# A change to a kernel

A Trainium2 kernel in raw Bass. Each change is traced through the code before it is run; then its result is given, and at the end why.

## The inputs

From the reference program:

~~~python
kernel_name = 'mk_macaron_d1_jaxref_r8_ea4a94'
~~~

The reference program's inputs, by name, type and shape:

~~~text
L0_attn_x: float32 [4, 1024, 128]
L0_attn_w_down_q: float32 [64, 128]
L0_attn_w_down_kv: float32 [64, 128]
L0_attn_w_up_q: float32 [1024, 64]
L0_attn_w_up_k: float32 [1024, 64]
L0_attn_w_up_v: float32 [1024, 64]
L0_attn_w_out: float32 [128, 1024]
L0_attn_ln_scale: float32 [128]
L0_attn_ln_bias: float32 [128]
L0_ffn_Wg: float32 [8, 128, 128]
L0_ffn_Wu: float32 [8, 128, 128]
L0_ffn_Wd: float32 [8, 128, 128]
L0_ffn_Wr: float32 [128, 8]
L0_ffn_temperature: float32 [1]
~~~

## The kernel

This version passes the check below. Parts that the changes do not touch are left out, as marked.

~~~python
from contextlib import ExitStack
import numpy as np
import concourse.bass as bass
from concourse import mybir
F32 = mybir.dt.float32
F16 = mybir.dt.float16
ALU = mybir.AluOpType
ACT = mybir.ActivationFunctionType
AX = mybir.AxisListType
B, S, D = 4, 1024, 128
H, DH = 16, 64
E, I = 8, 128
P = 128
T = B * S
NT = T // P
NQ = T // 512
TB = S // P
PAIRS = H // 2
UNITS = B * PAIRS
# ... lines 20 to 35 left out
def build(nc, x, wg, wu, wd, wr, temp, wdq, wdkv, wup_in, wuv, wo, lns, lnb, rope, out):
    with ExitStack() as ctx:
        def sb(name, shape, dt=F32):
            return ctx.enter_context(nc.sbuf_tensor(name, shape, dt))
        def sem(name):
            return ctx.enter_context(nc.semaphore(name))
        ps = ctx.enter_context(nc.psum_tensor("ps", [P, 8, 512], F32))
        xg = sb("xg", [P, B + 2, TB, D])
        xs = xg[:, 1:B + 1].rearrange("p b t d -> p (b t) d")
        ident = sb("ident", [P, P])
# ... lines 46 to 53 left out
        GT = (B + 2) * TB
# ... lines 55 to 57 left out
        rstd, nmr, rstd2, rr, nmrr, rstd_1 = (
            sb(n, [P, GT]) for n in ("rstd", "minus_mean_rstd", "rstd2", "rstd_both", "minus_mean_both", "rstd_plus_1"))
        in_sbuf = sb("chain_temporaries", [P, 8, GT])
        in_psum = ps[:, 4, 0:8 * GT].rearrange("p (c n) -> p c n", c=8)
        cq_t, ckv_t = xt_hi, xt_lo
        CV = 2 * DH + 1
        cv_all = sb("cv_all", [P, NT, CV], F16)
# ... lines 65 to 67 left out
        wdn = sb("w_down_twice", [P, 2, 2, DH])
        lnsb = sb("lnsb", [P, 2])
# ... lines 70 to 72 left out
        area_at = [0]
        def carve(n, dt=F32):
            words = n if dt is F32 else n // 2
            a = area[:, area_at[0]:area_at[0] + words]
            area_at[0] += words
            assert area_at[0] <= big, area_at
            return a if dt is F32 else a.bitcast(dt)
        FFN_WORDS, RING = 9 * 1024, 4
        area_at[0] = FFN_WORDS
# ... lines 82 to 96 left out
        split = [(st_r, wr_hi[:], wr_lo[:])] + [(st[n], *(t[:].rearrange("p e i -> p (e i)") for t in w_ffn[n]))
# ... lines 98 to 179 left out
        def chain(v, s, base):
            at = [0]
            def link(make, back=1):
                done = base + (at[0] + 1 - back)
# ... lines 184 to 188 left out
        def norm(v, g, groups, s_chain, base, s_done, home, twice=False):
            link, at = chain(v, s_chain, base)
            at_g = slice(g * TB, (g + groups) * TB)
            rt, nm, rt2, both, nmb, plus1, md = (t[:, at_g] for t in (rstd, nmr, rstd2, rr, nmrr, rstd_1, m_dif))
# ... lines 193 to 225 left out
        area_at[0] = 0
        qk = {n: carve(4 * S, F16).rearrange("p (u h n) -> p u h n", u=2, h=2) for n in ("Q1", "K1")}
        here, area_at[0] = area_at[0], big - (2 * 2 * S + TB * P)
# ... lines 229 to 242 left out
        area_at[0] = here
        p32_even = carve(2 * 1024).rearrange("p (s n) -> p s n", s=2)
# ... lines 245 to 249 left out
        rc = carve(4 * 512).rearrange("p (s c n) -> p s c n", s=2, c=2)
        r_hi = carve(12 * 512, F16).rearrange("p (b c n) -> p b c n", b=3, c=2)
        r_lo = carve(12 * 512, F16).rearrange("p (b c n) -> p b c n", b=3, c=2)
        cxt_hi = carve(S, F16).rearrange("p (t n) -> p t n", t=TB)
        cxt_lo = carve(S, F16).rearrange("p (t n) -> p t n", t=TB)
# ... lines 255 to 258 left out
        s_mf, s_mr = sem("misc_filled"), sem("misc_read")
        s_rc, s_rh, s_rl = sem("rotated_sum"), sem("rotated_hi"), sem("rotated_lo")
        s_sq, s_sk = ([[sem(f"{n}_stacked_{k}_{hd}") for hd in range(2)] for k in range(2)] for n in "qk")
        s_mm, s_mmz, s_mrow = sem("max_columns_done"), sem("max_columns_zeroed"), sem("max_row_stored")
        s_s, s_e32, s_e16, s_ea = sem("scores"), sem("exp_f32"), sem("exp_hi"), sem("exp_f32_in_place")
        s_pd, s_pp = sem("p_lo_dve"), sem("p_lo_pool")
        s_pv, s_rs, s_cx = sem("pv"), sem("row_sums_inverted"), sem("context")
        s_oh = sem("context_T_hi")
        def ffn(name):
# ... lines 268 to 283 left out
            first = name == "f1"
# ... lines 285 to 297 left out
            ROUTE_LINKS = 25
# ... lines 299 to 301 left out
            with nc.Block() as block:
                @block.sync
                def _(sp):
                    o_v = out.rearrange("(n p) d -> p n d", p=P)
                    def weights_to_all(i, t, k):
                        if k % E == 0:
                            sp.wait_ge(s_wo[k // E], 16 * (t + 1))
                        if i >= RING:
                            sp.wait_ge(s_gw, i - (RING - 1))
                        row = w_out[t, k // E, k % E, :].unsqueeze(0)
                        sp.dma_start(w_all[:, i % RING, :], row.broadcast_to([P, 512])).then_inc(s_wa[i % RING], 16)
                    def rows_out(t, a):
                        sp.wait_ge(s_wt, 2 * t + (a + 1))
                        sp.dma_start(w_out[t, a], w_rows[0:E, t % 2, a, :]).then_inc(s_wo[a], 16)
                    def write_out(n0, n1, added):
                        sp.wait_ge(s_y, added)
                        sp.dma_start(o_v[:, n0:n1, :], xs[:, n0:n1, :]).then_inc(s_out, 16)
                    def turn(t, last):
                        for k in range(16):
                            weights_to_all(t * 16 + k, t, k)
                            if not last and k >= 14:
                                rows_out(t + 1, k - 14)
                            if not first and t > 0 and k == 8:
                                write_out(TB * (t - 1), TB * t, 2 * t + 1)
                    if first:
                        load_sync(sp)
                    rows_out(0, 0)
                    rows_out(0, 1)
                    turns(turn)
                    if first:
                        sp.wait_ge(s_rope, 16)
                    else:
                        write_out(TB * (B - 1), TB * (B - 1) + 4, 2 * B)
                        write_out(TB * (B - 1) + 4, TB * B, 2 * B + 1)
                        sp.wait_ge(s_out, (B + 1) * 16)
                @block.tensor
                def _(pe):
                    def transpose(p, a):
                        pe.wait_ge(s_xn, 2 * p + (a + 1))
                        if a == 1:
                            pe.wait_ge(s_xlo, 2 * p + 1)
                        elif p > 0:
                            pe.wait_ge(s_y, 2 * p - 1)
                        for j in range(4):
                            last = nc.tensor.transpose(ps[:, 7, P * j:P * j + P], xn[:, a, j, :], ident[:])
                        last.then_inc(s_xT, 1)
                    def router(p):
                        pe.wait_ge(s_xlo, 2 * p + 2)
                        for j in range(TB):
                            cols = bass.ds(p * S + P * j, P)
# ... lines 352 to 365 left out
                    def gate_up(i, t, k):
                        e, b = k % E, k % 2
                        cols = bass.ds(t * S + 512 * (k // E), 512)
# ... lines 369 to 422 left out
                def _(act):
                    def normed(p, a):
                        act.wait_ge(s_rstd, min(p + 1, 3))
                        if p > 0:
                            act.wait_ge(s_xT, 2 * p + (a - 1))
                        for j in range(4):
                            n = 4 * a + j
                            xj = xg[:, bass.ds(p + 1, 1), n, :].rearrange("p b d -> p (b d)")
                            at_n = bass.ds((p + 1) * TB + n, 1)
                            last = nc.scalar.activation(xn[:, a, j, :], xj, ACT.Identity, scale=rstd[:, at_n], bias=nmr[:, at_n])
                        last.then_inc(s_xn, 1)
# ... lines 434 to 436 left out
                    def tanh_z(p):
                        act.wait_ge(s_zr, p + 1)
                        nc.scalar.activation(th, z, ACT.Tanh, scale=0.5).then_inc(s_th, 1)
                    def tanh_dist(p):
                        act.wait_ge(s_th, p + 1)
                        th_ = th.rearrange("p t e -> p (t e)")
                        for m, width in enumerate((0.1, 0.3)):
                            nc.scalar.activation(t01[:, m], th_, ACT.Tanh, scale=0.5 * 0.5 / width,
                                                 bias=tanh_bias[:, m:m + 1]).then_inc(s_tt, 1)
                        act.wait_ge(s_tt, 2 * p + 2)
                        nc.scalar.activation(abs01, t01, ACT.Abs, scale=0.5).then_inc(s_ex, 1)
                    def rows(p, a):
                        act.wait_ge(s_wr, 2 * p + (a + 1))
                        nc.scalar.copy(w_rows[0:E, p % 2, a, :], ps[0:E, 6, :]).then_inc(s_wt, 1)
                    def silu(i, t, k):
# ... lines 452 to 454 left out
                        nc.scalar.activation(gate[:, k % 2, :], ps[:, k % 2, :], ACT.Silu).then_inc(s_si, 1)
# ... lines 456 to 490 left out
                def _(pool):
                    def turn(t, last):
                        for k in range(16):
                            i = t * 16 + k
                            pool.wait_ge(s_si, i + 1)
                            pool.wait_ge(s_wa[i % RING], 16 * (i // RING + 1))
                            if i >= 2:
                                pool.wait_ge(s_hw, i - 1)
                            nc.gpsimd.tensor_tensor(gw[:, k % 2, :], gate[:, k % 2, :], w_all[:, i % RING, :],
                                                    ALU.mult).then_inc(s_gw, 1)
                            if first and k == 11:
                                up_low(pool, t)
                    if first:
                        identities(pool)
                    if first:
                        low_halves(pool)
                    turns(turn)
                @block.vector
                def _(v):
                    def lo(p, a):
                        v.wait_ge(s_xhi, 2 * p + (a + 1))
                        cols = bass.ds(p * S + 512 * a, 512)
                        nc.vector.tensor_tensor(xt_lo[:, cols], ps[:, 7, :], xt_hi[:, cols], ALU.subtract).then_inc(s_xlo, 1)
                    def logits(p):
                        v.wait_ge(s_z, p + 1)
                        nc.vector.tensor_scalar(z, ps[:, 7, 0:TB * E].rearrange("p (t e) -> p t e", e=E), rtemp[:, 0:1],
                                                None, ALU.mult).then_inc(s_zr, 1)
# ... lines 518 to 521 left out
                    def route(p):
                        link, at = chain(v, s_rc, p * ROUTE_LINKS)
# ... lines 524 to 527 left out
                        parts = []
                        def do(make, back=1):
                            parts.append(lambda: link(make, back))
                        parts.append(lambda: v.wait_ge(s_ex, p + 1))
# ... lines 532 to 534 left out
                        parts.append(lambda: v.wait_ge(s_zr, p + 1))
# ... lines 536 to 557 left out
                        def normalized():
                            assert at[0] == ROUTE_LINKS, at
                            v.wait_ge(s_rc, p * ROUTE_LINKS + ROUTE_LINKS)
                            tt(w, w, wide(r7), ALU.mult).then_inc(s_routed, 1)
                        return parts + [normalized]
                    def add_y(t, a):
# ... lines 564 to 566 left out
                        nc.vector.scalar_tensor_tensor(xq, y_, 0.5, xq, ALU.mult, ALU.add).then_inc(s_y, 1)
                    def turn(t, last):
# ... lines 569 to 572 left out
                        if not last:
                            between[3].append(lambda: lo(t + 1, 0))
                            between[5].append(lambda: lo(t + 1, 1))
                            after_[6].append(lambda: logits(t + 1))
                            jobs = [(route(t + 1), {k: 8 for k in range(7, 11)})]
                            if t == 0:
                                jobs.append((norm(v, 3, 2, s_ch, norm_at[0], s_rstd, in_psum)[0],
                                             {0: 4, 2: 4, 3: 4, 4: 4, 5: 4, 11: 5, 12: 5, 13: 5, 14: 5}))
                            for parts, n_after in jobs:
                                for k in range(16):
                                    for _ in range(n_after.get(k, 0)):
# ... lines 584 to 591 stand in the diff
                                after_[k] = []
                                if k == 1:
                                    after_[k].append(others.pop(0))
                                while mine or others:
                                    for some in (others, mine):
                                        if some:
                                            after_[k].append(some.pop(0))
                            assert not parts
                        if first and last:
                            for k in range(13):
                                after_[2 + k].append(lambda k=k: clear(v, k))
                        for k in range(16):
# ... lines 604 to 609 left out
                            nc.vector.tensor_tensor(hw[:, b, :], gw[:, b, :], ps[:, 2 + b, :], ALU.mult).then_inc(s_hw, 1)
# ... lines 611 to 615 left out
                    parts, at_ = norm(v, 1, 1, s_ch, 0, s_rstd, in_psum)
# ... lines 617 to 626 left out
                    nc.vector.memset(ps[:, 7, :], 0.0).then_inc(s_y0, 1)
# ... lines 628 to 630 left out
                    norm_parts, at_ = norm(v, 2, 1, s_ch, at_, s_rstd, in_psum)
# ... lines 632 to 635 left out
                    norm_parts = norm_parts[TB:]
                    while norm_parts or route_parts:
                        for parts in (route_parts, norm_parts):
                            if parts:
                                parts.pop(0)()
                    if first:
                        latent_out_low(v)
                        for c in (2, 3):
                            v.wait_ge(s_x[c], 16)
                    v.wait_ge(s_y0, 1)
                    turns(turn)
# ... lines 647 to 743 stand in the diff
        def tiles(kind, off, hd, *span):
            return [(kind, off, hd, i) for i in range(*span)]
# ... lines 746 to 757 stand in the diff
        def items(s, left):
            u = UNITS - 1 - left
            return [i for i in plan[s] if (2 * u + i[1] < CHUNKS if i[0] == "R" else i[1] <= left)]
        def read_by(item, left):
            return [i for s in range(STEPS) for i in items(s, left)].index(item) + 1
        def buffer_of(c):
            return ((c // 4) % 2, 2)[(c // 2) % 2], slice(512 * (c % 2), 512 * (c % 2) + 512)
        def rotation_read(c):
            if c < 7:
# ... lines 767 to 778 left out
        with nc.Block() as block:
            @block.tensor
            def _(pe):
                def misc(item, u, k, n, par, ot_read=None):
                    kind, off, hd, i = item
                    w, slot = u + off, (k + off) % 2
                    bank = ps[:, 6 + par, :]
                    if n >= 2:
                        pe.wait_ge(s_mr, n - 1)
# ... lines 788 to 793 stand in the diff
                        nc.tensor.matmul(bank, wup[:, which, 0, j0:j0 + P], src, start=True, stop=False)
                        last = nc.tensor.matmul(bank, wup[:, which, 1, j0:j0 + P], src, start=False, stop=True)
                    elif kind == "A":
                        if i == 0:
                            pe.wait_ge(s_sq[slot][hd], (w // 2 + 1) * 48)
                            pe.wait_ge(s_sk[slot][hd], (w // 2 + 1) * 48)
                        qt, kh = i // 2, i % 2
                        last = nc.tensor.matmul(bank, qk["Q1"][:, slot, hd, P * qt:P * qt + P],
                                                qk["K1"][:, slot, hd, 512 * kh:512 * kh + 512], start=True, stop=True)
                    elif kind == "M":
                        pe.wait_ge(s_mm, w * 2 + (hd + 1))
# ... lines 805 to 809 left out
                    else:
                        pe.wait_ge(s_oh, u * 2 + (i + 1))
                        pe.wait_ge(s_mr, ot_read[i])
# ... lines 813 to 818 left out
                def scores(u, k, s, kk):
                    hd, qh, kt = s // 8, (s // 4) % 2, 2 * (s % 4) + kk
                    if s % 8 == 0 and kk == 0:
                        pe.wait_ge(s_mrow, (u * 2 + (hd + 2)) * 16)
                    o = ps[:, 2 * (s % 2) + kk, :]
                    keys, qs = slice(P * kt, P * kt + P), slice(512 * qh, 512 * qh + 512)
                    nc.tensor.matmul(o, qk["K1"][:, k, hd, keys], qk["Q1"][:, k, hd, qs], start=True, stop=False)
                    return nc.tensor.matmul(o, qk["K2"][:, k, hd, keys], qk["Q2"][:, k, hd, qs], start=False, stop=True)
                def pv(u, k, s, kk):
                    kt = 2 * (s % 4) + kk
                    g = u * STEPS + s
                    latents = cv_all[:, (u // PAIRS) * TB + kt, :]
                    if kk == 0:
                        if s % 4 == 0:
                            pe.wait_ge(s_cx, u * 4 + (s // 4 + 1))
                        if g % 2 == 1:
                            pe.wait_ge(s_pd, (g + 1) // 2)
                        pe.wait_ge(s_pp, g + 1)
                    for j in range(4):
                        c = 512 * kk + P * j
                        o = ps[:, 4 + (s // 4) % 2, (DH + 1) * j:(DH + 1) * (j + 1)]
                        first = kt == 0 and j == 0
                        nc.tensor.matmul(o, p_hi[:, s % 4, c:c + P], latents[:, 0:DH + 1], start=first, stop=False,
                                         skip_group_check=True)
                        nc.tensor.matmul(o[:, 0:DH], p_hi[:, s % 4, c:c + P], latents[:, DH + 1:CV], start=False,
                                         stop=False, skip_group_check=True)
# ... lines 845 to 891 stand in the diff
                for m, item in enumerate(after):
                    misc(item, UNITS, 0, n + m, (n + m) % 2, [n + 1, n + 2])
            @block.vector
            def _(v):
                def misc(item, u, k, n, par):
                    kind, off, hd, i = item
                    w = u + off
                    bank = ps[:, 6 + par, :]
                    v.wait_ge(s_mf, n + 1)
                    if kind == "R":
# ... lines 902 to 906 left out
                        nc.vector.tensor_tensor(rb[:, c % 2, 1 - i, :], bank, sin, ALU.mult).then_inc(s_mr, 1)
                    elif kind == "A":
                        qt, kh = i // 2, i % 2
                        nc.vector.tensor_reduce(mx[:, hd, kh, qt:qt + 1], bank, AX.X, ALU.max).then_inc(s_mr, 1)
                        if i == 15:
                            v.wait_ge(s_mr, n + 1)
                            nc.vector.tensor_reduce(mm[:, hd, 0:8], mx[:, hd].rearrange("p k q -> p q k"), AX.X,
                                                    ALU.max).then_inc(s_mm, 1)
                    elif kind == "M":
                        if w > 0:
                            v.wait_ge(s_mrow, (w * 2 + hd) * 16)
# ... lines 918 to 970 stand in the diff
                    act.wait_ge(s_s, g + 1)
                    if g > 3:
                        act.wait_ge(s_pv, g - 3)
                    sc = ps[:, 2 * (s % 2):2 * (s % 2) + 2, :].rearrange("p b n -> p (b n)")
                    nc.scalar.activation(p_hi[:, s % 4, :], sc, ACT.Exp, scale=0.125).then_inc(s_e16, 1)
                    if s % 2 == 0:
                        nc.scalar.activation(p32_even[:, (s // 2) % 2, :], sc, ACT.Exp, scale=0.125).then_inc(s_e32, 1)
                    else:
                        nc.scalar.activation(p32_odd[:, (s // 2) % 2, :], ps[:, 3, :], ACT.Exp, scale=0.125).then_inc(s_e32, 1)
                        act.wait_ge(s_e16, g + 1)
                        nc.scalar.activation(ps[:, 2, :], ps[:, 2, :], ACT.Exp, scale=0.125).then_inc(s_ea, 1)
                def rot_hi(c):
                    act.wait_ge(s_rc, 2 * (c + 1))
                    group, kind = c // 4, (c // 2) % 2
                    if kind == 0 and group >= 2:
                        for done in s_sq[0] + s_sq[1]:
                            act.wait_ge(done, (group - 1) * 48)
                    if kind == 1 and group >= 1:
                        for done in s_sk[0] + s_sk[1]:
# ... lines 990 to 998 stand in the diff
                        if s + 1 < STEPS or left >= 1:
                            exps(u * STEPS + (s + 1), (s + 1) % STEPS)
                        if s in CASTS and 2 * u + CASTS[s] < CHUNKS:
                            rot_hi(2 * u + CASTS[s])
                run_units(prologue, unit)
            @block.gpsimd
            def _(pool):
                def low(g, s):
                    pool.wait_ge(s_e32, g + 1)
                    pool.wait_ge(s_e16, g + 1)
                    c0, src = (512, p32_odd) if s % 2 else (0, p32_even)
                    nc.gpsimd.tensor_tensor(p_lo[:, s % 4, c0:], src[:, (s // 2) % 2, :], p_hi[:, s % 4, c0:],
                                            ALU.subtract).then_inc(s_pp, 1)
                def rot_sum(c, i):
                    pool.wait_ge(s_mr, rotation_read(c))
                    if c >= 2:
                        pool.wait_ge(s_rl, 2 * (c - 1))
                    nc.gpsimd.tensor_tensor(rc[:, c % 2, i, :], ra[:, c % 2, i, :], rb[:, c % 2, i, :],
# ... lines 1017 to 1035 stand in the diff
                        for table, work in ((SUMS, rot_sum), (LOWS, rot_lo)):
                            if s in table and 2 * u + table[s][0] < CHUNKS:
                                work(2 * u + table[s][0], table[s][1])
                run_units(prologue, unit)
            @block.sync
            def _(sp):
                def stack(w, slot, hd, kind):
                    group, head = w // 2, 2 * (w % 2) + hd
                    sp.wait_ge(s_rh, 4 * group + 2 * kind + 2)
                    sp.wait_ge(s_rl, 2 * (4 * group + 2 * kind + 2))
                    b_ = buffer_of(4 * group + 2 * kind)[0]
# ... lines 1047 to 1051 left out
                    for name_, row, src in moves:
                        sp.dma_start(qk[name_][row:row + 64, slot, hd, :], src).then_inc((s_sq, s_sk)[kind][slot][hd], 16)
                def max_row(slot, hd, read):
                    sp.wait_ge(s_mr, read)
                    sp.dma_start(qk["Q2"][64:65, slot, hd, :], mt[0:8, hd, :]).then_inc(s_mrow, 16)
# ... lines 1057 to 1063 left out
                def unit(u, k, left, n, par):
                    max_row(k, 1, n + read_by(("M", 0, 1, 0), left))
                    if left >= 2:
                        sp.wait_ge(s_s, u * STEPS + 8)
# ... lines 1068 to 1072 left out
                    if left >= 2:
                        if u % 2 == 0:
                            stack(u + 2, k, 0, 1)
                        sp.wait_ge(s_s, (u + 1) * STEPS)
# ... lines 1077 to 1101 left out
~~~

## The check

Each version is built for the chip and then run in the instruction-level simulator with its race detector on. The run must end, and the outputs must be finite and agree with the reference within bounds. A version can fail by a data race, a semaphore race, a deadlock, NaN or inf, wrong values, a read of memory that it has not written, or a refusal by the build. The simulator fills memory that was never written with NaN and refuses most reads of bytes that still belong to an earlier tile.

## Change 1, to the kernel above

~~~diff
--- before.py
+++ after.py
@@ -584,8 +584,8 @@
                                         if parts:
                                             after_[k].append(parts.pop(0))
                                 assert not parts, len(parts)
-                        if first and t == 2:
-                            parts = norm(v, 1, 2, s_an, 0, s_ann, in_psum, True)[0]
+                        if first and t >= 2:
+                            parts, an_at[0] = norm(v, *((1, 2) if t == 2 else (3, 1)), s_an, an_at[0], s_ann, in_psum, True)
                             parts[0] = lambda stats=parts[0]: (v.wait_ge(s_y, 2 * t + 1), stats())
                             for k in range(1, 16):
                                 mine, others = [parts.pop(0) for _ in range(min(4, len(parts)))], after_[k]
@@ -647,97 +647,13 @@
                     add_y(B, 1)
         s_out = sem("out_written")
         s_an, s_ann = sem("attention_norm_chain"), sem("attention_norms")
-        NORM2_LINKS = 35
+        an_at = [0]
         ffn("f1")
-        area_at[0] = 0
-        yn = carve(2 * 512).rearrange("p (s j d) -> p s j d", s=2, j=4)
-        h32 = carve(2 * 512).rearrange("p (s n) -> p s n", s=2)
-        assert area_at[0] <= 2 * 2 * S
         s_yr, s_yn, s_yT = sem("y_residual"), sem("yn_done"), sem("yT_done")
         s_h32 = sem("h32_done")
         s_lat, s_lhi, s_llo = sem("latents_product"), sem("latents_hi"), sem("latents_lo")
-        with nc.Block() as block:
-            @block.vector
-            def _(v):
-                norm_parts = norm(v, B - 1, 2, s_an, 2 * TB + NORM2_LINKS, s_ann, in_sbuf, True)[0]
-                def some_norm(n):
-                    for f in norm_parts[:n]:
-                        f()
-                    del norm_parts[:n]
-                for q in range(NQ + 1):
-                    some_norm(12)
-                    if q < NQ:
-                        v.wait_ge(s_yn, q + 1)
-                        for n in range(4 * q, 4 * q + 4):
-                            nc.vector.tensor_scalar(xs[:, n, :], xs[:, n, :], rstd_1[:, TB + n:TB + n + 1], nmr[:, TB + n:TB + n + 1],
-                                                    ALU.mult, ALU.add).then_inc(s_yr, 1)
-                            some_norm(1)
-                    if q >= 1:
-                        p, cols, bank = q - 1, slice(512 * q - 512, 512 * q), 2 + 3 * ((q - 1) % 2)
-                        for k, dst in enumerate((cq_t, ckv_t)):
-                            v.wait_ge(s_lhi, 3 * p + k + 1)
-                            nc.vector.tensor_tensor(dst[64:128, cols], ps[64:128, bank + k, :], dst[64:128, cols],
-                                                    ALU.subtract).then_inc(s_llo, 1)
-                        v.wait_ge(s_lhi, 3 * p + 3)
-                        cvt = cv_all[:, 4 * p:4 * p + 4, :]
-                        nc.vector.tensor_tensor(cvt[:, :, DH + 1:CV], ps[:, bank + 2, 0:256].rearrange("p (t r) -> p t r", r=DH),
-                                                cvt[:, :, 0:DH], ALU.subtract).then_inc(s_llo, 1)
-            @block.scalar
-            def _(act):
-                def normed(q):
-                    if q >= 2:
-                        act.wait_ge(s_yT, q - 1)
-                    if q == NQ // 2:
-                        act.wait_ge(s_ann, 2)
-                    for j in range(4):
-                        n = 4 * q + j
-                        last = nc.scalar.activation(yn[:, q % 2, j, :], xs[:, n, :], ACT.Identity,
-                                                    scale=rr[:, TB + n:TB + n + 1], bias=nmrr[:, TB + n:TB + n + 1])
-                    last.then_inc(s_yn, 1)
-                def latents(q):
-                    cols, bank = slice(512 * q, 512 * q + 512), 2 + 3 * (q % 2)
-                    for k, dst in enumerate((cq_t, ckv_t)):
-                        act.wait_ge(s_lat, 3 * q + k + 1)
-                        nc.scalar.copy(dst[:, cols], ps[:, bank + k, :]).then_inc(s_lhi, 1)
-                    act.wait_ge(s_lat, 3 * q + 3)
-                    nc.scalar.copy(cv_all[:, 4 * q:4 * q + 4, 0:DH],
-                                   ps[:, bank + 2, 0:256].rearrange("p (t r) -> p t r", r=DH)).then_inc(s_lhi, 1)
-                normed(0)
-                for q in range(NQ):
-                    if q + 1 < NQ:
-                        normed(q + 1)
-                    act.wait_ge(s_yT, q + 1)
-                    if q >= 2:
-                        act.wait_ge(s_lat, 3 * (q - 1))
-                    nc.scalar.activation(h32[:, q % 2, :], ps[:, q % 2, :], ACT.Identity, scale=lnsb[:, 0:1],
-                                         bias=lnsb[:, 1:2]).then_inc(s_h32, 1)
-                    if q >= 1:
-                        latents(q - 1)
-                latents(NQ - 1)
-            @block.tensor
-            def _(pe):
-                def transposes(q):
-                    pe.wait_ge(s_yn, q + 1)
-                    if q >= 2:
-                        pe.wait_ge(s_h32, q - 1)
-                    for j in range(4):
-                        last = nc.tensor.transpose(ps[:, q % 2, P * j:P * j + P], yn[:, q % 2, j, :], ident[:])
-                    last.then_inc(s_yT, 1)
-                transposes(0)
-                for q in range(NQ):
-                    if q + 1 < NQ:
-                        transposes(q + 1)
-                    bank = 2 + 3 * (q % 2)
-                    pe.wait_ge(s_h32, q + 1)
-                    if q >= 2:
-                        pe.wait_ge(s_llo, 3 * (q - 1))
-                    for k in range(2):
-                        nc.tensor.matmul(ps[:, bank + k, :], wdn[:, k].rearrange("p r n -> p (r n)"), h32[:, q % 2, :],
-                                         start=True, stop=True).then_inc(s_lat, 1)
-                    for j in range(4):
-                        last = nc.tensor.matmul(ps[:, bank + 2, DH * j:DH * j + DH], h32[:, q % 2, P * j:P * j + P], wdn[:, 1, 0, :],
-                                                start=(j == 0), stop=True, skip_group_check=True)
-                    last.then_inc(s_lat, 1)
+        yn = p32_even[:, 0, :].rearrange("p (s j d) -> p s j d", s=2, j=4)
+        h32 = p32_even[:, 1, :].rearrange("p (s n) -> p s n", s=2)
         SUMS, CASTS, LOWS = {1: (6, 1), 7: (7, 0), 9: (7, 1), 15: (8, 0)}, {2: 6, 10: 7}, {3: (6, 0), 5: (6, 1), 11: (7, 0), 13: (7, 1)}
         CHUNKS = 4 * GROUPS
         STEPS = 16
@@ -746,12 +662,18 @@
         letters = {"a": tiles("A", 0, 1, 10, 16), "b": tiles("A", 1, 0, 16), "c": tiles("A", 1, 1, 10),
                    "r": [("R", n, 0, i) for n in (7, 8) for i in range(2)],
                    "T": tiles("OT", -1, 0, 2), "P": tiles("OP", -1, 0, 2), "m": tiles("M", 0, 1, 1), "n": tiles("M", 1, 0, 1)}
-        plan = {s: [letters[c].pop(0) for c in step] for s, step in enumerate(
-            "aa aaaa Tm Tbb r rPb Pbb bbbb bb bbbb bcn cccc r rcc cc c".split())}
+        of_letter = {c: list(tiles_) for c, tiles_ in letters.items()}
+        pe_order = ("axapayq apxaqay xTpqym pTxqryb xybpq rpbxqy bxPbpyqbP xpbybq bxbybpq bxbypbq bxcybpq pxncqcy rxcypq pcrxyq cxcpqy xcpcqcy").split()
+        dve_order = ("aaaL aSCaa TtLm Ttrb bL rbS bPbLbPC bb bbb LbbSb bCcbL ncc rc LcrS cc LCccc").split()
+        plan = {s: [letters[c].pop(0) for c in step if c not in "xypq"] for s, step in enumerate(pe_order)}
         assert not any(letters.values())
         letters = {"r": [("R", n, 0, i) for n in range(7) for i in range(2)], "a": tiles("A", 0, 0, 16), "m": tiles("M", 0, 0, 1),
                    "b": tiles("A", 0, 1, 10)}
-        before = [letters[c].pop(0) for c in "rrrrrrrrrraaaaaarraaaaaarraaaambbbbbbbbbb"]
+        pe_start = "ttltlrrrrtlrrrrtlaaaarrtlaaaarrtlaaaarrtaaaalmbbbbblSbbbbb"
+        dve_start = "NllrrrrNlrrrrNlaaaarrNlaaaarrlaaaarraaaalmbbbbblbbbbb"
+        act_start = "nnffnnhhxxccfnhccxfnhcxfnhcxfnhxfhfhxx"
+        pool_start = "ssssoossoossoooossoossoos"
+        before = [letters[c].pop(0) for c in pe_start if c in letters]
         assert not any(letters.values())
         read_before = {item: n + 1 for n, item in enumerate(before)}
         after = [("OT", -1, 0, 0), ("OT", -1, 0, 1), ("OP", -1, 0, 0), ("OP", -1, 0, 1)]
@@ -788,6 +710,8 @@
                     if kind == "R":
                         c = 2 * u + off
                         kind_, half_ = (c // 2) % 2, c % 2
+                        if c < 7:
+                            pe.wait_ge(s_llo, 3 * half_ + kind_ + 1)
                         which = 2 * kind_ + i
                         j0, t0 = P * ((c // 4) % 4), S * (c // 16) + 512 * half_
                         src = (cq_t, ckv_t)[kind_][:, t0:t0 + 512]
@@ -845,47 +769,71 @@
                         last = nc.tensor.matmul(o, p_lo[:, s % 4, c:c + P], latents[:, 0:DH + 1], start=False,
                                                 stop=(kt == 7), skip_group_check=True)
                     return last
+                def transposes(q):
+                    pe.wait_ge(s_yn, q + 1)
+                    if q >= 1:
+                        pe.wait_ge(s_h32, q)
+                    for j in range(4):
+                        last = nc.tensor.transpose(ps[:, 0, P * j:P * j + P], yn[:, q % 2, j, :], ident[:])
+                    last.then_inc(s_yT, 1)
+                def latents(q):
+                    pe.wait_ge(s_h32, q + 1)
+                    if q >= 2:
+                        pe.wait_ge(s_llo, 3 * (q - 1))
+                    for k in range(2):
+                        nc.tensor.matmul(ps[:, 2 + 2 * k + q % 2, :], wdn[:, k].rearrange("p r n -> p (r n)"), h32[:, q % 2, :],
+                                         start=True, stop=True).then_inc(s_lat, 1)
+                    for j in range(4):
+                        at = 256 * (q % 2) + DH * j
+                        last = nc.tensor.matmul(ps[:, 1, at:at + DH], h32[:, q % 2, P * j:P * j + P], wdn[:, 1, 0, :],
+                                                start=(j == 0), stop=True, skip_group_check=True)
+                    last.then_inc(s_lat, 1)
                 def prologue():
-                    for n, item in enumerate(before):
-                        misc(item, 0, 0, n, n % 2)
-                        if n == len(before) - 6:
+                    todo, qt, ql = list(before), 0, 0
+                    for c in pe_start:
+                        if c == "t":
+                            transposes(qt)
+                            qt += 1
+                        elif c == "l":
+                            latents(ql)
+                            ql += 1
+                        elif c == "S":
+                            pe.wait_ge(s_llo, 3 * NQ)
                             for s in range(2):
                                 scores(0, 0, s, 0)
                                 scores(0, 0, s, 1).then_inc(s_s, 1)
+                        else:
+                            n = len(before) - len(todo)
+                            misc(todo.pop(0), 0, 0, n, n % 2)
+                    assert not todo and qt == NQ and ql == NQ
                 def unit(u, k, left, n, par):
                     ot_read = [n + read_by(("OT", -1, 0, i), left) for i in range(2)]
                     for s in range(STEPS):
                         g = u * STEPS + s
-                        work = []
+                        work = {}
                         if s + 2 < STEPS or left >= 1:
                             t, v_, k_ = ((s + 2), u, k) if s + 2 < STEPS else (s + 2 - STEPS, u + 1, 1 - k)
-                            def both_read(g=g):
+                            def first_half(t=t, v_=v_, k_=k_, g=g):
                                 pe.wait_ge(s_e16, g + 1)
                                 pe.wait_ge(s_e32, g + 1)
-                            def even_half0(t=t, v_=v_, k_=k_):
-                                both_read()
-                                scores(v_, k_, t, 0)
-                            def even_half1(t=t, v_=v_, k_=k_):
-                                scores(v_, k_, t, 1).then_inc(s_s, 1)
-                            def odd_half1(t=t, v_=v_, k_=k_):
-                                both_read()
-                                scores(v_, k_, t, 1)
-                            def odd_half0(t=t, v_=v_, k_=k_, g=g):
-                                pe.wait_ge(s_pd, (g + 1) // 2)
-                                scores(v_, k_, t, 0).then_inc(s_s, 1)
-                            work += [odd_half1, odd_half0] if s % 2 else [even_half0, even_half1]
+                                scores(v_, k_, t, t % 2)
+                            def second_half(t=t, v_=v_, k_=k_, g=g):
+                                if t % 2:
+                                    pe.wait_ge(s_pd, (g + 1) // 2)
+                                scores(v_, k_, t, 1 - t % 2).then_inc(s_s, 1)
+                            work["x"], work["y"] = first_half, second_half
                         if g > 0:
                             u_, k_, s_ = (u, k, s - 1) if s > 0 else (u - 1, 1 - k, STEPS - 1)
-                            work += [lambda u_=u_, k_=k_, s_=s_: pv(u_, k_, s_, 0),
-                                     lambda u_=u_, k_=k_, s_=s_: pv(u_, k_, s_, 1).then_inc(s_pv, 1)]
+                            work["p"] = lambda u_=u_, k_=k_, s_=s_: pv(u_, k_, s_, 0)
+                            work["q"] = lambda u_=u_, k_=k_, s_=s_: pv(u_, k_, s_, 1).then_inc(s_pv, 1)
                         todo = items(s, left)
-                        todo = list(todo)
-                        for c in "wiwiwiwiii":
-                            if c == "i" and todo:
+                        for c in pe_order[s]:
+                            if c in work:
+                                work[c]()
+                            elif todo and todo[0] in of_letter.get(c, ()):
                                 misc(todo.pop(0), u, k, n, par, ot_read)
                                 n, par = n + 1, 1 - par
-                            if c == "w" and work:
-                                work.pop(0)()
+                        assert not todo
                 n = run_units(prologue, unit)
                 pv(UNITS - 1, (UNITS - 1) % 2, STEPS - 1, 0)
                 pv(UNITS - 1, (UNITS - 1) % 2, STEPS - 1, 1).then_inc(s_pv, 1)
@@ -918,53 +866,86 @@
                         nc.vector.tensor_scalar(mt[0:8, hd, :], bank[0:8, 0:P], 1.0 / MAX_SCALE, None, ALU.mult).then_inc(s_mr, 1)
                     elif kind == "OT":
                         c_ = slice(4 * i, 4 * i + 4)
-                        both = bank.rearrange("p (t n) -> p t n", t=4)
-                        nc.vector.tensor_copy(cxt_hi[:, c_, :], both).then_inc(s_oh, 1)
-                        v.wait_ge(s_oh, u * 2 + (i + 1))
-                        nc.vector.tensor_tensor(cxt_lo[:, c_, :], both, cxt_hi[:, c_, :], ALU.subtract).then_inc(s_mr, 1)
+                        nc.vector.tensor_copy(cxt_hi[:, c_, :], bank.rearrange("p (t n) -> p t n", t=4)).then_inc(s_oh, 1)
                     else:
                         grp = (u + (off + PAIRS)) // PAIRS
                         xo = xg[:, bass.ds(grp, 1), 4 * i:4 * i + 4, :].rearrange("p b t d -> p (b t) d")
                         nc.vector.tensor_tensor(xo, xo, bank.rearrange("p (t d) -> p t d", d=D), ALU.add).then_inc(s_mr, 1)
+                def context_low(item, u, par):
+                    i = item[3]
+                    c_ = slice(4 * i, 4 * i + 4)
+                    v.wait_ge(s_oh, u * 2 + (i + 1))
+                    nc.vector.tensor_tensor(cxt_lo[:, c_, :], ps[:, 6 + par, :].rearrange("p (t n) -> p t n", t=4), cxt_hi[:, c_, :],
+                                            ALU.subtract).then_inc(s_mr, 1)
                 def low(g, s):
                     v.wait_ge(s_ea, (g + 1) // 2)
                     v.wait_ge(s_e16, g + 1)
                     nc.vector.tensor_tensor(p_lo[:, s % 4, 0:512], ps[:, 2, :], p_hi[:, s % 4, 0:512],
                                             ALU.subtract).then_inc(s_pd, 1)
+                def latents_low(q):
+                    cols = slice(512 * q, 512 * q + 512)
+                    for k, dst in enumerate((cq_t, ckv_t)):
+                        v.wait_ge(s_lhi, 3 * q + k + 1)
+                        nc.vector.tensor_tensor(dst[64:128, cols], ps[64:128, 2 + 2 * k + q % 2, :], dst[64:128, cols],
+                                                ALU.subtract).then_inc(s_llo, 1)
+                    v.wait_ge(s_lhi, 3 * q + 3)
+                    cvt = cv_all[:, 4 * q:4 * q + 4, :]
+                    both = ps[:, 1, 256 * (q % 2):256 * (q % 2) + 256].rearrange("p (t r) -> p t r", r=DH)
+                    nc.vector.tensor_tensor(cvt[:, :, DH + 1:CV], both, cvt[:, :, 0:DH], ALU.subtract).then_inc(s_llo, 1)
                 def prologue():
                     v.sem_inc(s_cx, 2)
-                    for n, item in enumerate(before):
-                        misc(item, 0, 0, n, n % 2)
-                        if n % 2 == 1 and 3 <= n < 11:
-                            c = (n - 3) // 2
-                            v.wait_ge(s_rh, c + 1)
-                            b_, h_ = buffer_of(c)
-                            nc.vector.tensor_tensor(r_lo[:, b_, :, h_], rc[:, c % 2], r_hi[:, b_, :, h_], ALU.subtract).then_inc(s_rl, 2)
-                def context(u, grp):
-                    hd, qh = grp // 2, grp % 2
+                    norm_parts = norm(v, B, 1, s_an, an_at[0], s_ann, in_sbuf, True)[0]
+                    todo, ql = list(before), 0
+                    for c in dve_start:
+                        if c == "N":
+                            for part in norm_parts[:11]:
+                                part()
+                            del norm_parts[:11]
+                        elif c == "l":
+                            latents_low(ql)
+                            ql += 1
+                        else:
+                            n = len(before) - len(todo)
+                            misc(todo.pop(0), 0, 0, n, n % 2)
+                    assert not todo and ql == NQ and not norm_parts
+                def row_sums(u, grp):
                     o = ps[:, 4 + grp % 2, 0:4 * (DH + 1)].rearrange("p (t r) -> p t r", r=DH + 1)
                     v.wait_ge(s_pv, u * STEPS + (4 * grp + 4))
                     v.wait_ge(s_cx, u * 4 + (grp + 2))
                     nc.vector.reciprocal(rsum, o[:, :, DH]).then_inc(s_rs, 1)
+                def context(u, grp):
+                    hd, qh = grp // 2, grp % 2
+                    o = ps[:, 4 + grp % 2, 0:4 * (DH + 1)].rearrange("p (t r) -> p t r", r=DH + 1)
                     v.wait_ge(s_rs, u * 4 + (grp + 1))
                     nc.vector.tensor_tensor(cx[:, 4 * qh:4 * qh + 4, DH * hd:DH * hd + DH], o[:, :, 0:DH],
                                             rsum.unsqueeze(2).broadcast_to([P, 4, DH]), ALU.mult).then_inc(s_cx, 1)
                 def unit(u, k, left, n, par):
                     for s in range(STEPS):
                         todo = items(s, left)
-                        for m, item in enumerate(todo):
-                            misc(item, u, k, n, par)
-                            n, par = n + 1, 1 - par
-                            if s % 2 == 0 and m == min(1, len(todo) - 1):
-                                low(u * STEPS + (s + 1), s + 1)
-                        if s % 2 == 0 and not todo:
-                            low(u * STEPS + (s + 1), s + 1)
-                        if s % 4 == 0 and (u > 0 or s > 0):
-                            context(u, s // 4 - 1) if s > 0 else context(u - 1, 3)
+                        grp = (u, s // 4 - 1) if s > 3 else (u - 1, 3)
+                        for c in dve_order[s]:
+                            if c == "L":
+                                low(u * STEPS + (s + 1 - s % 2), s + 1 - s % 2)
+                            elif c == "S":
+                                if u > 0 or s > 3:
+                                    row_sums(*grp)
+                            elif c == "C":
+                                if u > 0 or s > 3:
+                                    context(*grp)
+                            elif c == "t":
+                                context_low(converted, u, 1 - par)
+                            elif todo and todo[0] in of_letter.get(c, ()):
+                                converted = todo.pop(0)
+                                misc(converted, u, k, n, par)
+                                n, par = n + 1, 1 - par
+                        assert not todo
                 n = run_units(prologue, unit)
+                row_sums(UNITS - 1, 3)
                 context(UNITS - 1, 3)
                 for m, item in enumerate(after):
                     misc(item, UNITS, 0, n + m, (n + m) % 2)
+                    if item[0] == "OT":
+                        context_low(item, UNITS, (n + m) % 2)
             @block.scalar
             def _(act):
                 def exps(g, s):
@@ -990,9 +971,41 @@
                             act.wait_ge(done, group * 48)
                     b_, h_ = buffer_of(c)
                     nc.scalar.copy(r_hi[:, b_, :, h_], rc[:, c % 2]).then_inc(s_rh, 1)
+                def normed(q):
+                    if q >= 2:
+                        act.wait_ge(s_yT, q - 1)
+                    if q == NQ - 2:
+                        act.wait_ge(s_ann, 3)
+                    for j in range(4):
+                        n = 4 * q + j
+                        last = nc.scalar.activation(yn[:, q % 2, j, :], xs[:, n, :], ACT.Identity,
+                                                    scale=rr[:, TB + n:TB + n + 1], bias=nmrr[:, TB + n:TB + n + 1])
+                    last.then_inc(s_yn, 1)
+                def residual(q):
+                    act.wait_ge(s_yn, q + 1)
+                    for n in range(4 * q, 4 * q + 4):
+                        nc.scalar.activation(xs[:, n, :], xs[:, n, :], ACT.Identity, scale=rstd_1[:, TB + n:TB + n + 1],
+                                             bias=nmr[:, TB + n:TB + n + 1]).then_inc(s_yr, 1)
+                def affine(q):
+                    act.wait_ge(s_yT, q + 1)
+                    if q >= 2:
+                        act.wait_ge(s_lat, 3 * (q - 1))
+                    nc.scalar.activation(h32[:, q % 2, :], ps[:, 0, :], ACT.Identity, scale=lnsb[:, 0:1],
+                                         bias=lnsb[:, 1:2]).then_inc(s_h32, 1)
+                def latents_high(q):
+                    cols = slice(512 * q, 512 * q + 512)
+                    for k, dst in enumerate((cq_t, ckv_t)):
+                        act.wait_ge(s_lat, 3 * q + k + 1)
+                        nc.scalar.copy(dst[:, cols], ps[:, 2 + 2 * k + q % 2, :]).then_inc(s_lhi, 1)
+                    act.wait_ge(s_lat, 3 * q + 3)
+                    both = ps[:, 1, 256 * (q % 2):256 * (q % 2) + 256].rearrange("p (t r) -> p t r", r=DH)
+                    nc.scalar.copy(cv_all[:, 4 * q:4 * q + 4, 0:DH], both).then_inc(s_lhi, 1)
                 def prologue():
-                    for c in range(6):
-                        rot_hi(c)
+                    done = dict.fromkeys("nxfhc", 0)
+                    for c in act_start:
+                        {"n": normed, "x": residual, "f": affine, "h": latents_high, "c": rot_hi}[c](done[c])
+                        done[c] += 1
+                    assert [done[c] for c in "nxfhc"] == [NQ, NQ, NQ, NQ, 6]
                     exps(0, 0)
                 def unit(u, k, left, n, par):
                     for s in range(STEPS):
@@ -1017,19 +1030,15 @@
                                             (ALU.subtract, ALU.add)[i]).then_inc(s_rc, 1)
                 def rot_lo(c, i):
                     pool.wait_ge(s_rh, c + 1)
-                    if c == 4:
-                        pool.wait_ge(s_rl, 2 * c)
                     b_, h_ = buffer_of(c)
                     nc.gpsimd.tensor_tensor(r_lo[:, b_, i, h_], rc[:, c % 2, i, :], r_hi[:, b_, i, h_],
                                             ALU.subtract).then_inc(s_rl, 1)
                 def prologue():
-                    for c in range(6):
-                        for i in range(2):
-                            rot_sum(c, i)
-                        if c >= 4:
-                            for i in range(2):
-                                rot_lo(c, i)
-                    rot_sum(6, 0)
+                    done = dict.fromkeys("so", 0)
+                    for c in pool_start:
+                        {"s": rot_sum, "o": rot_lo}[c](done[c] // 2, done[c] % 2)
+                        done[c] += 1
+                    assert [done[c] for c in "so"] == [13, 12]
                 def unit(u, k, left, n, par):
                     for s in range(STEPS):
                         low(u * STEPS + s, s)
~~~

### Trace

1. Hunks in order.
- Hunk 1: in `ffn("f1")` the norm runs for `t >= 2`: groups (1,2) at t=2, (3,1) at t=3; chain base carried in `an_at`; `s_an`, `s_ann`, `s_y`.
- Hunk 2: the latents block is removed; `yn` and `h32` now alias `p32_even[:, 0]` and `p32_even[:, 1]`.
- Hunk 3: order strings for PE and DVE steps and four prologues.
- Hunk 4: PE `misc` "R" gains `wait_ge(s_llo, 3 * half_ + kind_ + 1)` for c < 7.
- Hunk 5: PE `transposes` (bank 0), `latents` (banks 2-5, halves of bank 1), new prologue, `first_half`/`second_half`.
- Hunk 6: DVE `context_low`, `latents_low`, `row_sums` split off; norm of group B in the prologue.
- Hunk 7: ACT `normed`, `residual`, `affine`, `latents_high`.
- Hunk 8: Pool takes all `rot_lo`; the `c == 4` wait goes.

2. Norm counts. `s_ann` is raised at t=2, t=3 and in the DVE prologue: 3, matching `wait_ge(s_ann, 3)` at q=6 (tiles 24-27, group 4). At t=3, `s_y >= 7` follows the same formula that gave 5 at t=2, one batch later. Four "N" take 44 parts; the old constant `2 * TB + 35` implies 8+35 = 43 links for one group, plus a final part gives 44. The body of `norm` is left out.

3. String counts. `pe_start`: 8 t, 8 l, 14 r, 16 a, 10 b. `act_start`: n 8, f 8, h 8, x 8, c 6. `pool_start`: 13 s, 12 o. The asserts hold. `yn` takes 1024 words as 2×4×128, `h32` 1024 as 2×512; both fit their half of `p32_even`.

4. Deadlock in the prologue? PE: t0 t1 t2 l0 l1 r0-r3 t3 l2 ... ACT: n0 n1 f0 f1 n2 n3 h0 h1 x0 x1 c0 c1 f2. t2 needs `s_yn >= 3` (n2, which needs `s_yT >= 1`) and `s_h32 >= 2` (f1, needing t1). n3 needs `s_yT >= 2`. h0 needs l0, reachable after t2. c0 needs `s_rc >= 2`: Pool s(0,·) after r reads, which need DVE l0, l1 after h0, h1. r0 (c=0) waits `s_llo >= 1`, c=1 waits 4, c=2 waits 2, c=3 waits 5. f2 needs `s_yT >= 3` and `s_lat >= 3`. Each of these is met; the following trips repeat the pattern shifted.

5. Bank 0. PE order is t0 t1 t2 with `s_h32 >= q`: t2 waits f1, and t3 waits f2 (`s_h32 >= 3`). Each transpose waits for the read of the previous one, so bank 0 is guarded.

6. Banks 2-5. `latents(q)` writes `2 + 2k + q % 2` after `s_llo >= 3(q-1)`, the full DVE read of q-2, which itself follows the ACT read through `s_lhi`. Parity keeps q and q+1 in different banks here. Closed by that wait.

7. Bank 1. Formerly the third product went to `bank + 2` with `bank = 2 + 3 * (q % 2)`: banks 4 and 7, one per parity. Now `ps[:, 1, at:at + DH]` with `at = 256 * (q % 2) + DH * j`: both parities share bank 1 on all 128 partitions. Is the PE write of q+1 ordered against the ACT and DVE reads of q?
- `latents(1)` waits only `s_h32 >= 2` (f1), no `s_llo` wait since q < 2. It writes columns 256-511 of bank 1.
- ACT h0 reads `ps[:, 1, 0:256]` after `s_lat >= 3`, the end of `latents(0)`. Nothing ties it to `s_lat >= 6`, and `latents(1)` does not wait for `s_lhi >= 3`.
- `pe_start` issues l0 and l1 back to back ("ttltl" is t t l t l). This corrects step 4's order: t0 t1 l0 t2 l1. t2 needs n2 and f1, both before h0 in the ACT order, so l1 is still free of h0; step 4's reachability is unaffected.
- DVE l0 reads columns 0-255 after `s_lhi >= 3`; this also has no path from l1. DVE l1 reads columns 256-511 after `s_lhi >= 6`, at which time ACT h2 cannot run, as l2 waits `s_llo >= 3` only; l2 comes in PE order after r for c=1, which waits `s_llo >= 4`, not 6. So l2's write to columns 0-255 may overlap DVE's third op of l1 unless f2 orders it: f2 follows c0, c1, and c1 needs `s_rc >= 4`, hence `s_mr` from DVE after l1. That pair is ordered.
- The Trainium skill, "PSUM — Partial Sum Buffer", states that two engines on one bank and quadrant collide even at disjoint columns, with wrong reads, and that guarding is by bank. The pair l1 (PE write) against h0 (ACT read) and against DVE l0, plus DVE l0's read against ACT h1's read of bank 1, are unordered by any printed line. The data bytes are disjoint; `start=(j == 0)` clears only bits, so values survive, but the bank conflict stands.

8. Middle trip, q=3. l3 waits f3 and `s_llo >= 6`. ACT order "fnhccxf": f2 n4 h2 c2 c3 x2 f3, so h2 is issued before f3; DVE l2 reads bank 1 after h2, and c2 needs r reads that follow l2 on DVE. Later, "fnhxfhf": f5 n7 h5 x5 f6: l6 waits f6 and `s_llo >= 15` (DVE l4). DVE l5 reads bank 1 columns 256-511 after h5 with no link to l6. A second unordered bank-1 pair.

9. `xs` in place. `residual(q)` waits `s_yn >= q + 1`, so its overwrite follows `normed(q)`'s read on completion. `rstd_1` for q=6,7 is covered by n6's `s_ann` wait. The later DVE "OP" add into `xg` has no printed `s_yr` wait; `exps(0, 0)` follows x7 on ACT and feeds the chain, without a wait on `s_yr`; the old code raised `s_yr` on DVE itself. A possible, later fault.

10. Alias of `p32_even`. `exps(0, 0)` writes `p32_even[:, 0]` (the `yn` bytes) after `s_s >= 1`, behind `s_llo >= 24`, which follows all transposes and latents. "S" also frees banks 0-3. Banks 4-5 are first written by `pv` after that. Closed.

11. Removed `c == 4` wait: all `r_lo` writes are now on Pool, on identical partitions; `rot_sum(c)` waits `s_rl >= 2(c-1)`. Order s00 s01 s10 s11 o00 o01 s20: `s_rl >= 2` is met before s20. No gap.

12. Unit loop. `second_half` for odd t writes bank 2 after `s_pd`; `context_low` uses `1 - par`, the bank just converted, and raises `s_mr` before the next item ("Tt" adjacent in both steps). "S" precedes "C" for each group: steps 1, 5/6, 10/11, 14/15 give groups (u-1,3), 0, 1, 2. Counts keep the old formulas.

13. Weighing. The builder asserts hold and no cycle appears. The earliest fault is bank 1: `latents(1)` writing while h0 and DVE l0 read, with no semaphore between them on any schedule. The `s_yr` gap ranks below. The doubt is whether the detector flags disjoint columns of one bank. Forecast: a data race on PSUM bank 1 in the attention prologue.

Verdict before the run: it fails with a data race (chance of passing: 30 in 100).

### Result

The version failed with a data race.

~~~text
PsumBankConflict: PSUM bank conflict (core 0): Activation READ(ps) and the earlier PE WRITE(ps) both use PSUM bank 1, partitions 0-31, and nothing orders them: the earlier instruction is PE instruction #840 and engine Activation is only synchronized with PE instructions through #830.
Prior Instruction I-2810 :  PE Matmult out=[dt.float32@ps_set+960:[[4096, 128], [1, 64]]] in=[dt.float32@w_down_twice_set+128:[[256, 128], [1, 64]], dt.float32@area_set+6016:[[30720, 128], [1, 128]]] start_tensor_calc=False stop_tensor_calc=True tile_size=(128, 128) tile_position=(0, 0)  update:S[latents_product]++1
Current Instruction I-28450 : ACT TensorCopy wait:S[latents_product]>=3 out=[dt.float16@cv_all_set:[[4128, 128], [129, 4], [1, 64]]] in=[dt.float32@ps_set+512:[[4096, 128], [1, 256]]]  update:S[latents_hi]++1
~~~

## Trying a fix

Step 7 found this fault. PE instruction #840 writes `ps_set+960`, the j = 3 block of `latents(1)`; the ACT copy reads from `ps_set+512`, `latents_high(0)`, with `s_lat >= 3` reaching only #830. The third product must wait until DVE has finished the previous quarter.

~~~diff
--- before.py
+++ after.py
@@ -784,4 +784,6 @@
                         nc.tensor.matmul(ps[:, 2 + 2 * k + q % 2, :], wdn[:, k].rearrange("p r n -> p (r n)"), h32[:, q % 2, :],
                                          start=True, stop=True).then_inc(s_lat, 1)
+                    if q >= 1:
+                        pe.wait_ge(s_llo, 3 * q)
                     for j in range(4):
                         at = 256 * (q % 2) + DH * j
~~~

`s_llo >= 3 * q` follows both reads of quarter q - 1, since DVE waits for ACT through `s_lhi`. ACT's next bank 1 read follows that PE write, so the ACT/DVE read pair is ordered too. No cycle appears: `act_start` puts each h before the next quarter's f from f2 on, and h0 and DVE l0 need nothing of l1. A hidden fault in the reordered units remains the main risk; passing is likelier than not. Chance of passing: 76 in 100.

The patched version passed the check.

The run confirms that this wait ends the conflict with no deadlock or second fault; it was not run on a chip. The patch cures the fault and keeps the column halves, giving up the overlap of a bank 1 product with the reads of the previous one. That overlap is lost only at q = 1: for each later q, a PE item ahead of `latents(q)` already waits through `s_mr` for a DVE item issued after `latents_low(q - 1)`. "the previous quarter" is wrong: `NQ` is 8, so q counts eighths. No hunk was tested alone.

## Why change 1 failed

The rule comes from the Trainium skill, "PSUM — Partial Sum Buffer": two engines must not use one bank × quadrant at once, even at disjoint columns. Before the change, the parities stood in banks 4 and 7, so a wait for the reads of two trips back was enough. With one bank for both, the order has to reach the previous trip, and at q = 1 no wait gave it.

A chip would be harmed when the accesses overlap: the page reports `PSUM_COLLISION` and wrong reads (not run for this kernel).

The trace in hindsight. Step 7 decided it; the result settles that disjoint columns are flagged.
- Step 4, "t0 t1 t2 l0 l1": the order is t0 t1 l0 t2 l1, corrected in step 7.
- Step 7, "l0 and l1 back to back": t2 lies between. In "ACT h2 cannot run, as l2 waits `s_llo >= 3` only" the reason is wrong: that wait does not hold l2 back until DVE l1 is done, but f2 does, as the same bullet goes on to say. "values survive" holds only for the data stored in PSUM: colliding reads can return wrong data.
- Step 8, "no link to l6": PE item 29 precedes l6 and waits `s_mr >= 28`, raised by DVE items issued after l5, the kind of chain step 7 accepted.
- Step 12, "10/11, 14/15": S/C stand at 9/10 and 13/15.

Step 2's 44 parts were inferred from the old constant, since most of `norm` is left out; step 7's l2 chain used the partly left-out `rotation_read`. Step 9's "A possible, later fault" is none: DVE `low(1, 1)`, issued before any "OP" item, waits `s_e16 >= 2`, which ACT raises only after x7 in its queue. The `s_yr` lines are the same in the patched version.

To carry over. When a double-buffered PSUM output moves from two banks into two column halves of one bank, check that each matmul into that bank is ordered, by its own wait or through a chain, after the ACT and DVE reads of the previous trip, not only of two trips back. Run trip 1 by hand, where a `q >= 2` wait does not yet apply.
